# A change to a kernel

A Trainium2 kernel in raw Bass. Each change is traced through the code before it is run; then its result is given, and at the end why.

## The inputs

From the reference program:

~~~python
kernel_name = 'mk_gnn_ffn_d2_gnn_r8_d0b781'
~~~

The reference program's inputs, by name, type and shape:

~~~text
x: float32 [2500, 256]
src: int32 [80000]
dst: int32 [80000]
edge_type_8: int32 [80000]
L0_gnn_basis: float32 [4, 256, 256]
L0_gnn_comp: float32 [8, 4]
L0_gnn_loop_weight: float32 [256, 256]
L0_gnn_bias_param: float32 [256]
L0_ffn_attention_mask: float32 [8, 1, 1, 512]
L0_ffn_wr: float32 [256, 1]
L0_ffn_br: float32 [1]
L0_ffn_w1: float32 [256, 1024]
L0_ffn_b1: float32 [1024]
L0_ffn_w2: float32 [1024, 256]
L0_ffn_b2: float32 [256]
L1_gnn_g0: float32 [256]
L1_gnn_b0: float32 [256]
L1_gnn_W1a: float32 [256, 256]
L1_gnn_b1a: float32 [256]
L1_gnn_g1: float32 [256]
L1_gnn_bt1: float32 [256]
L1_gnn_W1b: float32 [256, 256]
L1_gnn_b1b: float32 [256]
L1_gnn_W2a: float32 [256, 256]
L1_gnn_b2a: float32 [256]
L1_gnn_g2: float32 [256]
L1_gnn_bt2: float32 [256]
L1_gnn_W2b: float32 [256, 256]
L1_gnn_b2b: float32 [256]
L1_ffn_sW1: float32 [256, 256]
L1_ffn_sb1: float32 [256]
L1_ffn_sW2: float32 [256, 128]
L1_ffn_sb2: float32 [128]
L1_ffn_sW3: float32 [128, 256]
L1_ffn_sb3: float32 [256]
L1_ffn_eW1: float32 [4, 256, 128]
L1_ffn_eb1: float32 [4, 128]
L1_ffn_eW2: float32 [4, 128, 64]
L1_ffn_eb2: float32 [4, 64]
L1_ffn_eW3: float32 [4, 64, 256]
L1_ffn_eb3: float32 [4, 256]
L1_ffn_gW: float32 [256, 4]
L1_ffn_gb: float32 [4]
~~~

## The kernel

This version passes the check below. Parts that the changes do not touch are left out, as marked.

~~~python
from contextlib import ExitStack
import concourse.bass as bass
from concourse import mybir
F32 = mybir.dt.float32
BF16 = mybir.dt.bfloat16
I32 = mybir.dt.int32
U16 = mybir.dt.uint16
ALU = mybir.AluOpType
ACT = mybir.ActivationFunctionType
AX = mybir.AxisListType.X
P = 128
N = 2500
D = 256
KD = D // P
E = 80000
TP = 125
NT = N // TP
TG = 4
G = NT // TG
GN = TP * TG
CH = E // P
CJ = CH // TP
U = 4
PAD = CH + 2 * U
R = 8
NB = 4
H = 1024
HM = H // P
KEEP = 1249
EPS = 1e-5
NE = 4
EH1, EH2 = 128, 64
FAR = 4096.0
PARTS = 3
EXACT = 254.0
AB = 5
TB = 8
BLOCKS = [(0, 8), (8, 16), (16, 20)]
class Count:
    def __init__(self, sem):
        self.sem, self.base, self.k, self.reg, self.per = sem, 0, 0, None, 0
    def step(self, ins):
        ins.then_inc(self.sem, 1)
        self.k += 1
        return self.at(self.k)
    def at(self, k):
        return self.base + k if self.reg is None else self.reg * self.per + (self.base + k)
    def enter(self, reg, per):
        self.base, self.k, self.reg, self.per = self.base + self.k, 0, reg, per
    def leave(self, trips):
        assert self.k == self.per, (self.k, self.per)
        self.base, self.k, self.reg = self.base + trips * self.per, 0, None
def gnn_ffn_kernel(nc, a, out, h_table, x_table):
    with ExitStack() as ctx:
        def sb(name, shape, dt=F32):
            return ctx.enter_context(nc.sbuf_tensor(name, shape, dt))
        def sem(name):
            return ctx.enter_context(nc.semaphore(name))
        bank = [ctx.enter_context(nc.psum_tensor(f"bank{i}", [P, 512], F32)) for i in range(8)]
        bank16 = [b[:, :].bitcast(BF16) for b in bank]
        class Area:
            def __init__(self, name, words):
                self.t, self.words, self.n = sb(name, [P, words]), words, 0
            def take(self, words, parts=P, dt=None):
                v = self.t[0:parts, self.n:self.n + words]
                self.n += words
                assert self.n <= self.words, (self.n, self.words)
                return v if dt is None else v.bitcast(dt)
            def anew(self, at=0):
                self.n = at
                return self
        NH = N // 2
        X = sb("X", [TP, NT, D])
        adj = Area("adj", NT * NH)
# ... lines 75 to 80 left out
        zeros = sb("zeros", [P, P], BF16)
        node_no = sb("node_no", [P, NT * P], U16)
# ... lines 83 to 87 left out
        earlier = sb("earlier", [TP, TG * NE * NE])
        src_of = sb("src_of", [P, PAD], I32)
        dst_of = sb("dst_of", [P, PAD])
        rng = sb("rng", [1, 2 * NT], I32)
        slot = sb("slot", [P, U], I32)
        stats = sb("stats", [TP, TG, 6])
        mv = sb("mv", [TP, TG, 2])
# ... lines 95 to 126 left out
        near = adj.take(CH, NT)
        chunk_no = adj.take(CH, NT)
        bias_row = adj.take(D, 1)
        nrm = low.anew(4100).take(TG * D, TP).rearrange("p (t d) -> p t d", t=TG)
        hot_src = rows.anew().take(U * NH, P, BF16).rearrange("p (u n) -> p u n", u=U)
        mid.anew()
        abf = mid.take(NH, TP, BF16)
        over_junk = mid.take(NH, TP, BF16)
        msg = mid.take(U * D).rearrange("p (u d) -> p u d", u=U)
        onehot = mid.take(U * P).rearrange("p (u n) -> p u n", u=U)
        hot16 = mid.take(U * P // 2, P, BF16).rearrange("p (u n) -> p u n", u=U)
        hrow_of = mid.take(PAD, P, I32)
        agg = low.anew().take(NT * D, TP).rearrange("p (t d) -> p t d", t=NT)
        AT = adj.anew().take(NT * NH, TP, BF16).rearrange("p (t n) -> p t n", t=NT)
        at_flat = adj.anew().take(NT * NH, TP, BF16)
        XT = rows.anew().take(KD * N).rearrange("p (k n) -> p k n", k=KD)
        mid.anew()
        WB = mid.take(N)
# ... lines 145 to 153 left out
        Y = rows.anew().take(NT * D, TP).rearrange("p (t d) -> p t d", t=NT)
        Ys = mid.anew().take(PARTS * NT * D // 2, TP, BF16).rearrange("p (s t d) -> p s t d", s=PARTS, t=NT)
        ZT = mid.anew().take(KD * N).rearrange("p (k n) -> p k n", k=KD)
# ... lines 157 to 186 left out
        consts = sem("consts")
# ... lines 188 to 190 left out
        spread_ok, spread_bc, lohi_ok, lohi_t, rng_ok = (sem(n) for n in (
            "spread_ok", "spread_bc", "lohi_ok", "lohi_t", "rng_ok"))
# ... lines 193 to 196 left out
        hst_dma = [sem(f"hst_dma{i}") for i in range(2)]
        used, hot, slot_ok = sem("used"), sem("hot"), sem("slot_ok")
        gathered = [sem(f"gathered{u}") for u in range(U)]
        tile_sum, tile_read, a_read, over_ok, at_t, at_ev, at_ok = (sem(n) for n in (
            "tile_sum", "tile_read", "a_read", "over_ok", "at_t", "at_ev", "at_ok"))
        split_a, split_d, u_mm, u_act, u_dve = (sem(n) for n in ("split_a", "split_d", "u_mm", "u_act", "u_dve"))
        over_max_ok, over_mm, flag_ok = sem("over_max_ok"), sem("over_mm"), sem("flag_ok")
        few_table, few_dma, few_slot, few_used, few_made, few_sum, few_read, few_t, few_ev, few_xt = (sem(n) for n in (
# ... lines 205 to 207 left out
        f1, f1e, f2, f2e = sem("f1"), sem("f1e"), sem("f2"), sem("f2e")
# ... lines 209 to 215 left out
        LN = {"stage0": 0, "stage1": 1, "stage2": 2, "stage3": 3}
        @block.sync
        def _(sp):
            def node_dma(dst, src, lo, hi, s):
                sp.dma_start(dst(0, lo), src(0, lo)).then_inc(s, 16)
                sp.dma_start(dst(lo, hi), src(lo, hi)).then_inc(s, 16)
# ... lines 222 to 243 left out
            sp.sem_inc(table_ok, 1)
            sp.wait_ge(at_ok, 1)
            sp.dma_start(w1, a["L0_ffn_w1"].rearrange("(k p) n -> p k n", p=P)).then_inc(ld_ffn, 16)
            sp.dma_start(w2, a["L0_ffn_w2"].rearrange("(k p) n -> p k n", p=P)).then_inc(ld_ffn, 16)
            sp.dma_start(b2_row, a["L0_ffn_b2"].unsqueeze(0)).then_inc(ld_ffn, 16)
            sp.wait_ge(f2e, 2 + NT)
            for i, name in enumerate(("L1_gnn_W1a", "L1_gnn_W1b", "L1_gnn_W2a", "L1_gnn_W2b")):
                sp.dma_start(gw[:, i, :, :], a[name].rearrange("(k p) n -> p k n", p=P)).then_inc(ld_gin, 16)
            for dst, name in ((b1b_row, "L1_gnn_b1b"), (b2b_row, "L1_gnn_b2b")):
                sp.dma_start(dst, a[name].unsqueeze(0)).then_inc(ld_gin, 16)
            sp.wait_ge(flag_ok, 1)
            inexact = sp.value_load(flag[0:1, 0:1], min_val=0, max_val=1)
# ... lines 256 to 282 left out
        def _(pool):
            pool.memset(ident[:, :], 0.0).then_inc(consts, 1)
            pool.memset(ones[:, :], 1.0).then_inc(consts, 1)
            pool.memset(zeros[:, :], 0.0).then_inc(consts, 1)
            pool.memset(m_exact[:, :], -EXACT).then_inc(consts, 1)
            pool.memset(half[:, :], -0.5).then_inc(consts, 1)
            pool.memset(tri[:, :], 1.0).then_inc(consts, 1)
            pool.memset(earlier[:, :], 1.0).then_inc(consts, 1)
            pool.memset(dst_of[:, CH:PAD], -1.0).then_inc(consts, 1)
            pool.memset(src_of[:, CH:PAD], 0).then_inc(consts, 1)
            pool.memset(hrow_of[:, CH:PAD], 0).then_inc(consts, 1)
            pool.iota(node_no[:, :], pattern=[[1, NT * P]], base=0, channel_multiplier=0,
                      allow_small_or_imprecise_dtypes=True).then_inc(consts, 1)
            pool.iota(chunk_no, pattern=[[1, CH]], base=0, channel_multiplier=0,
                      allow_small_or_imprecise_dtypes=True).then_inc(consts, 1)
            pool.iota(tile_lo[:, :], pattern=[[1, 1]], base=0, channel_multiplier=TP,
                      allow_small_or_imprecise_dtypes=True).then_inc(consts, 1)
            pool.iota(tile_hi[:, :], pattern=[[1, 1]], base=TP, channel_multiplier=TP,
                      allow_small_or_imprecise_dtypes=True).then_inc(consts, 1)
            pool.wait_ge(consts, 14)
            pool.affine_select(out=ident[:, :], in_=ident[:, :], compare_op=ALU.not_equal, fill=1.0,
                               base=0, pattern=[[-1, P]], channel_multiplier=1).then_inc(consts, 1)
            pool.affine_select(out=tri[:, :], in_=tri[:, :], compare_op=ALU.is_gt, fill=0.0,
                               base=0, pattern=[[-1, TP]], channel_multiplier=1).then_inc(consts, 1)
            pool.affine_select(out=earlier[:, :].rearrange("p (t e j) -> p t e j", t=TG, e=NE),
                               in_=earlier[:, :].rearrange("p (t e j) -> p t e j", t=TG, e=NE),
                               compare_op=ALU.is_gt, fill=0.0, base=0,
                               pattern=[[0, TG], [1, NE], [-1, NE]], channel_multiplier=0).then_inc(consts, 1)
            def col(dst, name, **kw):
                pool.dma_start(dst, a[name].rearrange("(m p) -> p m", **kw)).then_inc(ld_small, 16)
# ... lines 313 to 322 left out
            def ln_root(g, ln):
                pool.wait_ge(ln_var, g + (ln * G + 1))
                pool.tensor_tensor(rstd[:, :], veps[:, :], half[0:TP, 0:TG], ALU.pow).then_inc(ln_rstd, 1)
# ... lines 326 to 328 left out
            pool.reg_mov(sent, 0)
            pool.wait_ge(rng_ok, 1)
            with pool.Fori(0, NT) as t:
                first = pool.value_load(rng[0:1, bass.ds(t, 1)], min_val=0, max_val=CH - 1)
                end = pool.value_load(rng[0:1, bass.ds(t + NT, 1)], min_val=1, max_val=CH + U)
                with pool.Fori(first, end, U) as c:
                    n = pool.snap(sent, min_val=0, max_val=NT * PAD)
                    for u in range(U):
                        pool.wait_ge(slot_ok, n + (u + 1))
                        pool.sem_inc(pool_passed, 1)
                        pool.wait_ge(table_ok, 1)
                        pool.indirect_dma_start(msg[:, u, :], None, h_table,
                                                bass.IndirectOffsetOnAxis(slot[:, u:u + 1], 0)).then_inc(gathered[u], 16)
                    pool.reg_add(sent, sent, U)
            with pool.Fori(0, G) as g:
# ... lines 344 to 354 left out
            for times in range(3):
# ... lines 356 to 359 left out
                with pool.If(inexact > 0):
                    pool.wait_ge(few_table, 1 + times)
                    with pool.Fori(0, NT) as t:
                        first = pool.value_load(rng[0:1, bass.ds(t, 1)], min_val=0, max_val=CH - 1)
                        end = pool.value_load(rng[0:1, bass.ds(t + NT, 1)], min_val=1, max_val=CH + U)
                        with pool.Fori(first, end, U) as c:
                            n = pool.snap(sent, min_val=0, max_val=2 * NT * PAD)
                            for u in range(U):
                                pool.wait_ge(few_slot, n + (u + 1))
                                pool.sem_inc(pool_passed, 1)
                                pool.wait_ge(few_table, 1 + times)
                                pool.indirect_dma_start(few_msg[:, u, :], None, x_table,
                                                        bass.IndirectOffsetOnAxis(slot[:, u:u + 1], 0)).then_inc(few_landed[u], 16)
                            pool.reg_add(sent, sent, U)
            pool.wait_ge(ld_moe, 16 * 10)
# ... lines 375 to 379 left out
        def _(dve):
            order = Count(dve_order)
            def link(ins):
                dve.wait_ge(dve_order, order.step(ins))
# ... lines 384 to 387 left out
            nc.vector.scalar_tensor_tensor(out=edge_f[:, 1, :], in0=edge_f[:, 0, :], scalar=float(R),
                                           in1=edge_f[:, 1, :], op0=ALU.mult, op1=ALU.add).then_inc(edges_f, 1)
            targets = edge_f[:, 2, :].rearrange("p (j e) -> p j e", j=CJ)
            order.step(nc.vector.tensor_reduce(cmax[:, 0, :], targets, AX, ALU.max))
            link(nc.vector.tensor_reduce(cmax[:, 1, :], targets, AX, ALU.min))
            dve.wait_ge(consts, 17)
            order.step(nc.vector.tensor_copy(ident16[:, :], ident[:, :]))
            for i in range(2):
                nc.vector.tensor_tensor(
                    spread[:, i, :].rearrange("p (q j) -> p q j", j=CJ),
                    ident[0:TP, 0:TP].unsqueeze(2).to_broadcast([TP, TP, CJ]),
                    cmax[:, i, :].unsqueeze(1).to_broadcast([TP, TP, CJ]), ALU.mult).then_inc(spread_ok, 1)
            for i, dst in enumerate((src_of, hrow_of, dst_of)):
                dve.wait_ge(edges_t, i + 1)
                v = dst[:, 0:CH].rearrange("p (q j) -> p j q", j=CJ)
                nc.vector.tensor_copy(v[:, 0:4, :], bank[2 * i][:, 0:4 * TP].rearrange("p (j q) -> p j q", j=4)).then_inc(edges_ev, 1)
                nc.vector.tensor_copy(v[:, 4, :], bank[2 * i + 1][:, 0:TP]).then_inc(edges_ev, 1)
            for i, (limit, op, far, red) in enumerate(((tile_lo, ALU.is_lt, FAR, ALU.min), (tile_hi, ALU.is_ge, -FAR, ALU.max))):
# ... lines 406 to 414 left out
            nc.vector.scalar_tensor_tensor(out=lohi[:, 1:2], in0=lohi[:, 0:1], scalar=float(U + 1), in1=lohi[:, 1:2],
                                           op0=ALU.add, op1=ALU.max).then_inc(lohi_ok, 1)
            dve.wait_ge(lohi_t, 1)
            dve.wait_ge(edges_ev, 6)
            nc.vector.tensor_copy(rng[:, :], bank[2][0:1, 0:2 * NT]).then_inc(rng_ok, 1)
            dve.wait_ge(ld_w0, 64)
            for b in range(NB):
                for r in range(R):
# ... lines 423 to 426 left out
                    else:
                        dve.wait_ge(dve_order, order.at(order.k - R + 1))
                        order.step(nc.vector.scalar_tensor_tensor(out=w, in0=basis[:, b, :, :], scalar=c, in1=w,
                                                                  op0=ALU.mult, op1=ALU.add))
            dve.wait_ge(dve_order, order.at(order.k))
            dve.sem_inc(w0_ok, 1)
            def layernorm(g, ln):
                for j in range(TG):
                    s = order.step(nc.vector.bn_stats(stats[:, j, :], X[:, bass.ds(g * TG + j, 1), :].rearrange("p a d -> p (a d)")))
                dve.wait_ge(dve_order, s)
                dve.sem_inc(dve_passed, 1)
                for j in range(TG):
                    s = order.step(nc.vector.bn_aggr(mv[:, j, :], stats[:, j, :]))
                dve.wait_ge(dve_order, s)
                nc.vector.tensor_scalar(veps[:, :], mv[:, :, 1], EPS, None, ALU.add).then_inc(ln_var, 1)
                dve.wait_ge(ln_rstd, g + (ln * G + 1))
                dve.wait_ge(ln_t, g + (ln * G + 1))
                if ln == 3:
                    dve.wait_ge(ln_kept, 1 + 2 * G)
                elif ln:
                    dve.wait_ge(ln_kept, g + ((ln - 1) * G + 1))
                for j in range(TG):
                    nc.vector.tensor_scalar(nrm[:, j, :], X[:, bass.ds(g * TG + j, 1), :].rearrange("p a d -> p (a d)"),
                                            mv[:, j, 0:1], rstd[:, j:j + 1], ALU.subtract, ALU.mult).then_inc(ln_nrm, 1)
            dve.wait_ge(ld_x, 32)
            LN_STEPS = 2 * TG
            with dve.Fori(0, G) as g:
                order.enter(g, LN_STEPS)
                layernorm(g, 0)
                for j in range(TG):
# ... lines 457 to 461 left out
                    xt = X[:, bass.ds(g * TG + j, 1), :].rearrange("p a d -> p (a d)")
                    nc.vector.tensor_tensor(xt, xt, bank[6][0:TP, 0:D], ALU.add).then_inc(h_dve, 1)
            order.leave(G)
            made = dve.alloc_register("made")
            dve.reg_mov(made, 0)
            dve.wait_ge(rng_ok, 1)
            with dve.Fori(0, NT) as t:
                first = dve.value_load(rng[0:1, bass.ds(t, 1)], min_val=0, max_val=CH - 1)
                end = dve.value_load(rng[0:1, bass.ds(t + NT, 1)], min_val=1, max_val=CH + U)
                with dve.Fori(first, end, U) as c:
                    n = dve.snap(made, min_val=0, max_val=NT * PAD)
                    for u in range(U):
                        dve.wait_ge(used, n + (u + 1))
                        nc.vector.tensor_copy(slot[:, u:u + 1], hrow_of[:, bass.ds(c + u, 1)]).then_inc(slot_ok, 1)
                        targets = node_no[:, bass.ds(t * TP, P)]
                        nc.vector.tensor_scalar(hot16[:, u, :], targets, dst_of[:, bass.ds(c + u, 1)], None, ALU.is_equal).then_inc(hot, 1)
                        nc.vector.tensor_scalar(hot_src[:, u, :], node_no[:, 0:N], src_of[:, bass.ds(c + u, 1)], None, ALU.is_equal).then_inc(hot, 1)
                        nc.vector.tensor_scalar(onehot[:, u, :], targets, dst_of[:, bass.ds(c + u, 1)], None, ALU.is_equal).then_inc(hot, 1)
                    dve.reg_add(made, made, U)
            dve.wait_ge(h_dve, 3 + 3 * NT)
            dve.wait_ge(tile_read, 1 + NT)
            link(nc.vector.tensor_tensor(X[:, :, :], X[:, :, :], agg, ALU.add))
            dve.wait_ge(at_ev, 2 + len(BLOCKS) * NT)
            step = N + TP
            own = at_flat[:, 0:(NT - 1) * step].rearrange("p (t q) -> p t q", q=step)[:, :, 0:TP]
            last = at_flat[:, (NT - 1) * step:NT * N]
            nc.vector.tensor_tensor(own, own, ident16[0:TP, 0:TP].unsqueeze(1).to_broadcast([TP, NT - 1, TP]), ALU.add).then_inc(at_ok, 1)
            nc.vector.tensor_tensor(last, last, ident16[0:TP, 0:TP], ALU.add).then_inc(at_ok, 1)
            dve.wait_ge(over_ok, 1 + NT)
            nc.vector.tensor_reduce(over_max[:, :], over[:, :], AX, ALU.max).then_inc(over_max_ok, 1)
            dve.wait_ge(over_mm, 1)
# ... lines 493 to 511 left out
            for t in range(NT):
# ... lines 513 to 520 left out
                if t:
                    dve.wait_ge(dve_order, order.at(order.k - 2))
                s = order.step(nc.vector.scalar_tensor_tensor(out=rank_tri, in0=WB[0:TP, at:at + TP], scalar=w,
                                                              in1=tri[:, :], op0=ALU.is_equal, op1=ALU.mult,
# ... lines 525 to 529 left out
                                                op0=ALU.is_lt, op1=ALU.mult))
            with dve.Fori(0, G) as g:
                for j in range(TG):
                    dve.wait_ge(f2, g * TG + (j + 1))
                    xt = X[:, bass.ds(g * TG + j, 1), :].rearrange("p a d -> p (a d)")
                    nc.vector.scalar_tensor_tensor(out=xt, in0=bank[4 + j % 2][0:TP, 0:D],
                                                   scalar=gate_w[:, bass.ds(g * TG + j, 1)], in1=xt,
                                                   op0=ALU.mult, op1=ALU.add).then_inc(f2e, 1)
            dve.wait_ge(f2e, 2 + NT)
            with dve.Fori(0, G) as g:
                order.enter(g, LN_STEPS)
                layernorm(g, 2)
# ... lines 542 to 546 left out
            def bn_affine(i_gamma, i_beta, times):
                for k in range(KD):
                    s = order.step(nc.vector.bn_aggr(bn_mv[:, k, :], bn_st[:, k, :, :].rearrange("p g s -> p (g s)")))
                dve.wait_ge(dve_order, s)
                nc.vector.tensor_scalar(bn_ve[:, :], bn_mv[:, :, 1], EPS, None, ALU.add).then_inc(bn_ve_ok, 1)
                dve.wait_ge(bn_rs_ok, times)
                link(nc.vector.tensor_tensor(bn_sc[:, :], bn_rs[:, :], gin_col[:, i_gamma, :], ALU.mult))
                link(nc.vector.tensor_tensor(bn_ms[:, :], bn_mv[:, :, 0], bn_sc[:, :], ALU.mult))
                link(nc.vector.tensor_tensor(bn_bi[:, :], gin_col[:, i_beta, :], bn_ms[:, :], ALU.subtract))
# ... lines 556 to 564 left out
            for h, (lo, hi) in enumerate(((0, NT // 2), (NT // 2, NT))):
                link(nc.vector.tensor_tensor(Y[:, lo:hi, :], Y[:, lo:hi, :],
                                             bn_row[:, 0:D].unsqueeze(1).to_broadcast([TP, NT // 2, D]), ALU.mult))
                nc.vector.tensor_tensor(Y[:, lo:hi, :], Y[:, lo:hi, :],
                                        bn_row[:, D:2 * D].unsqueeze(1).to_broadcast([TP, NT // 2, D]), ALU.add).then_inc(y_ok, 1)
            dve.wait_ge(y_ok, 2)
            for layer in range(2):
                with dve.If(inexact > 0):
                    dve.wait_ge(at_ok, 2)
                    with dve.Fori(0, NT) as t:
                        first = dve.value_load(rng[0:1, bass.ds(t, 1)], min_val=0, max_val=CH - 1)
                        end = dve.value_load(rng[0:1, bass.ds(t + NT, 1)], min_val=1, max_val=CH + U)
                        with dve.Fori(first, end, U) as c:
                            n = dve.snap(made, min_val=0, max_val=2 * NT * PAD)
                            for u in range(U):
                                dve.wait_ge(few_used, n + (u + 1))
                                nc.vector.tensor_copy(slot[:, u:u + 1], src_of[:, bass.ds(c + u, 1)]).then_inc(few_slot, 1)
                                nc.vector.tensor_scalar(few_hot[:, u, :], node_no[:, bass.ds(t * TP, P)],
                                                        dst_of[:, bass.ds(c + u, 1)], None, ALU.is_equal).then_inc(few_made, 1)
                            dve.reg_add(made, made, U)
                        dve.wait_ge(few_sum, t + (layer * NT + 1))
                        dve.wait_ge(few_t, t + (layer * NT + 1))
                        yt = Y[:, bass.ds(t, 1), :].rearrange("p a d -> p (a d)")
                        nc.vector.tensor_tensor(few_tile, yt, bank[0][0:TP, 0:D], ALU.add).then_inc(few_read, 1)
                with dve.Else():
                    for h in range(2):
# ... lines 591 to 619 left out
            def v3(i):
                return small[:, i, :].rearrange("p (t e) -> p t e", t=TG)
            def over_e(col):
                return col.unsqueeze(2).to_broadcast([TP, TG, NE])
# ... lines 624 to 664 left out
        def _(act):
            def ln_copy(g, ln, dst):
                act.wait_ge(ln_t, g + (ln * G + 2))
                for k in range(KD):
                    nc.scalar.activation(dst(k), bank[k][:, 0:GN], ACT.Copy).then_inc(ln_ev, 1)
            with act.Fori(0, G) as g:
                ln_copy(g, 0, lambda k: pT0[:, k, :])
                for j in range(TG):
                    act.wait_ge(hst_free, g * TG + (j + 1))
                    for b in (0, 1):
                        act.wait_ge(h_mm, g * (5 * TG) + (5 * j + b + 1))
                        nc.scalar.activation(hst[:, j % 2, b * 512:(b + 1) * 512], bank[2 + b][0:TP, :], ACT.Copy).then_inc(h_act, 1)
            act.wait_ge(consts, 17)
            with act.Fori(0, NT) as t:
                act.wait_ge(tile_sum, t + 1)
                nc.scalar.activation(agg[:, bass.ds(t, 1), :].rearrange("p a d -> p (a d)"), bank[0][0:TP, 0:D], ACT.Copy).then_inc(tile_read, 1)
                act.wait_ge(at_t, t * len(BLOCKS) + 1)
                act.wait_ge(over_ok, t + 1)
                for i in range(AB):
                    nc.scalar.activation(abf[:, i * GN:(i + 1) * GN], bank[1 + i][0:TP, 0:GN], ACT.Copy).then_inc(a_read, 1)
                act.wait_ge(a_read, t * AB + 2 * AB)
                nc.scalar.activation(over_junk, abf, ACT.Relu, bias=m_exact[0:TP, :],
                                     accum_out=over[:, bass.ds(t, 1)]).then_inc(over_ok, 1)
                for b, (lo, hi) in enumerate(BLOCKS):
                    act.wait_ge(at_t, t * len(BLOCKS) + (b + 2))
                    nc.scalar.activation(AT[:, lo:hi, bass.ds(t * TP, TP)],
                                         bank16[6 + b % 2][0:TP, :].rearrange("p (s n) -> p s n", n=P)[:, 0:hi - lo, 0:TP],
                                         ACT.Copy).then_inc(at_ev, 1)
            act.wait_ge(ld_small, 16 * 15)
            with act.Fori(0, G) as g:
# ... lines 695 to 765 left out
        def _(pe):
# ... lines 767 to 774 left out
            pe.sem_inc(hst_free, 2)
            pe.sem_inc(tile_read, 1)
            pe.sem_inc(f1e, 4)
            pe.sem_inc(f2e, 2)
            pe.sem_inc(c1e, KD)
            pe.sem_inc(c2e, 2)
            pe.sem_inc(a_read, AB)
            pe.sem_inc(over_ok, 1)
            pe.sem_inc(at_t, 1)
            pe.sem_inc(at_ev, 2)
# ... lines 785 to 789 left out
            pe.sem_inc(wb_ok, 1)
            pe.wait_ge(consts, 17)
            pe.wait_ge(edges_f, 1)
            for i in range(3):
# ... lines 794 to 810 left out
            def ln_transposes(g, ln, ev_before):
                pe.wait_ge(ln_nrm, g * TG + (ln * NT + TG))
                if ev_before is not None:
                    pe.wait_ge(ln_ev, ev_before)
                for k in range(KD):
                    for j in range(TG):
                        last = nc.tensor.transpose(bank[k][:, j * TP:(j + 1) * TP], nrm[:, j, k * P:(k + 1) * P], ident[0:TP, 0:TP])
                last.then_inc(ln_t, 1)
# ... lines 819 to 836 left out
            pe.reg_mov(summed, 1)
            landed = pe.alloc_register("landed")
            pe.reg_mov(landed, 16)
            def chunks(t, start):
                n = pe.snap(summed, min_val=1, max_val=NT * PAD)
                l = pe.snap(landed, min_val=16, max_val=16 * NT * PAD)
                for u in range(U):
                    new = start and u == 0
                    pe.wait_ge(hot, (n - 1) * 3 + (3 * u + 2))
                    for i in range(AB):
                        if new:
                            pe.wait_ge(a_read, t * AB + (i + 1))
                        mm(bank[1 + i][:, 0:GN], hot16[:, u, :], hot_src[:, u, i * GN:(i + 1) * GN],
                           start=new, stop=True, skip_group_check=True)
                    if new:
                        pe.wait_ge(tile_read, t + 1)
                    pe.wait_ge(hot, (n - 1) * 3 + (3 * u + 3))
                    pe.wait_ge(gathered[u], l)
                    mm(bank[0][:, 0:D], onehot[:, u, :], msg[:, u, :], start=new, stop=True,
                       skip_group_check=True).then_inc(used, 1)
                pe.reg_add(summed, summed, U)
                pe.reg_add(landed, landed, 16)
            def transpose_rows(t):
                pe.wait_ge(a_read, t * AB + 2 * AB)
                for b, (lo, hi) in enumerate(BLOCKS):
                    pe.wait_ge(at_ev, t * len(BLOCKS) + (b + 1))
                    for s in range(lo, hi):
                        last = nc.tensor.transpose(bank16[6 + b % 2][0:TP, (s - lo) * P:(s - lo) * P + TP],
                                                   abf[:, s * TP:(s + 1) * TP], ident16[0:TP, 0:TP])
                    last.then_inc(at_t, 1)
            def tile(t, before):
                first = pe.value_load(rng[0:1, bass.ds(t, 1)], min_val=0, max_val=CH - 1)
                end = pe.value_load(rng[0:1, bass.ds(t + NT, 1)], min_val=1, max_val=CH + U)
                chunks(t, True)
                if before:
                    transpose_rows(t - 1)
                with pe.Fori(first + U, end, U):
                    chunks(t, False)
                mm(bank[0][:, 0:2], zeros[:, :], zeros[:, 0:2], start=False, stop=True, skip_group_check=True).then_inc(tile_sum, 1)
            pe.wait_ge(h_act, 2 + 2 * NT)
            pe.wait_ge(h_dve, 3 + 3 * NT)
# ... lines 878 to 881 left out
            pe.wait_ge(over_max_ok, 1)
            pe.wait_ge(at_ev, 2 + len(BLOCKS) * NT)
            mm(bank[7][0:1, 0:1], over_max[:, :], ones[0:TP, 0:1], start=True, stop=True).then_inc(over_mm, 1)
            pe.wait_ge(flag_ok, 1)
            inexact = pe.value_load(flag[0:1, 0:1], min_val=0, max_val=1)
# ... lines 887 to 899 left out
            with pe.Fori(0, G) as g:
# ... lines 901 to 905 left out
                    last.then_inc(f1, 1)
                pe.wait_ge(f1e, g * HM + (HM + 4))
                for j in range(TG):
                    pe.wait_ge(f2e, g * TG + (j + 1))
                    o = bank[4 + j % 2][0:TP, 0:D]
                    for m in range(HM):
                        mm(o, hT[:, m, j * TP:(j + 1) * TP], w2[:, m, :], start=(m == 0), stop=False)
                    mm(o, ones[0:1, 0:TP], b2_row, start=False, stop=True).then_inc(f2, 1)
            with pe.Fori(0, G) as g:
                ln_transposes(g, 2, g * KD + 2 * KD * G)
# ... lines 916 to 919 left out
            pe.wait_ge(ld_gin, 96)
            for layer in range(2):
                def few_round(new):
                    n = pe.snap(summed, min_val=1, max_val=2 * NT * PAD)
                    l = pe.snap(landed, min_val=16, max_val=2 * 16 * NT * PAD)
                    for u in range(U):
                        pe.wait_ge(few_made, n + u)
                        pe.wait_ge(few_landed[u], l)
                        mm(bank[0][:, 0:D], few_hot[:, u, :], few_msg[:, u, :], start=new and u == 0, stop=True,
                           skip_group_check=True).then_inc(few_used, 1)
                    pe.reg_add(summed, summed, U)
                    pe.reg_add(landed, landed, 16)
                with pe.If(inexact > 0):
                    pe.wait_ge(ln_ev, 3 * KD * G)
                    with pe.Fori(0, NT) as t:
                        first = pe.value_load(rng[0:1, bass.ds(t, 1)], min_val=0, max_val=CH - 1)
                        end = pe.value_load(rng[0:1, bass.ds(t + NT, 1)], min_val=1, max_val=CH + U)
                        pe.wait_ge(few_read, t + (layer * NT + 1))
                        few_round(True)
                        with pe.Fori(first + U, end, U):
                            few_round(False)
                        mm(bank[0][:, 0:2], zeros[:, :], zeros[:, 0:2], start=False, stop=True,
                           skip_group_check=True).then_inc(few_sum, 1)
                        pe.wait_ge(few_read, t + (layer * NT + 2))
                        pe.wait_ge(few_ev, t + (layer * NT + 1))
# ... lines 945 to 952 left out
                        def neighbours(s, start):
                            for part in range(PARTS):
                                for i in range(AB):
                                    if start and part == 0 and f == 1 and i >= 3:
                                        pe.wait_ge(u_act, layer * 6 + 1)
                                        pe.wait_ge(u_dve, layer * 4 + 1)
                                    w = Ys[:, part, bass.ds(s, 1), f * P:(f + 1) * P].rearrange("p a n -> p (a n)")
                                    v = AT[:, bass.ds(s, 1), i * GN:(i + 1) * GN].rearrange("p a n -> p (a n)")
                                    last = mm(bank[(5 * f + i) % 8][:, 0:GN], w, v, start=start and part == 0, stop=True,
                                              skip_group_check=True)
                            last.then_inc(u_mm, 1)
# ... lines 964 to 1020 left out
GATE_STEPS = 15
_INS = ["x", "src", "dst", "edge_type_8", "L0_gnn_basis", "L0_gnn_comp", "L0_gnn_loop_weight", "L0_gnn_bias_param",
# ... lines 1023 to 1027 left out
def kernel(**inputs):
# ... lines 1029 to 1034 left out
    for name in _INS:
        v = _np.ascontiguousarray(inputs[name])
        arrays[f"in_{name}"] = v
        args[name] = nc.dram_tensor(f"in_{name}", v.shape, _mybir.dt.from_np(v.dtype), kind="ExternalInput").ap()
    out = nc.dram_tensor("out_dram", (N, D), _mybir.dt.float32, kind="ExternalOutput").ap()
    h_table = nc.dram_tensor("h_table", (N * R, D), _mybir.dt.float32, kind="Internal").ap()
    x_table = nc.dram_tensor("x_table", (N, D), _mybir.dt.float32, kind="Internal").ap()
# ... lines 1042 to 1045 left out
~~~

## The check

Each version is built for the chip and then run in the instruction-level simulator with its race detector on. The run must end, and the outputs must be finite and agree with the reference within bounds. A version can fail by a data race, a semaphore race, a deadlock, NaN or inf, wrong values, a read of memory that it has not written, or a refusal by the build. The simulator fills memory that was never written with NaN and refuses most reads of bytes that still belong to an earlier tile. The race detector takes semaphore waits and drains, with what follows from them, as order. Queue order serves between TensorE's matmuls and transposes, except in the row-tile case below; on another engine it does not order a compute instruction's write after an earlier compute instruction's read, whatever the distance. It also counts as data races, when nothing orders them, two engines on one PSUM bank and 32-partition quadrant, reads included; two matmuls from different row tiles of one tiling mode into one bank and quadrant; and two Pool instructions in which different Q7 cores both read or both write the same 16 partitions, the cores being counted from each operand's start partition. A wait on an engine's compute instruction covers its earlier compute instructions. Most reads of SBUF or PSUM bytes last written under another tensor's name are refused, padding included.

## Change 1, to the kernel above

~~~diff
--- before.py
+++ after.py
@@ -21,7 +21,8 @@
 CH = E // P
 CJ = CH // TP
 U = 4
-PAD = CH + 2 * U
+PRE = U
+PAD = PRE + CH + 2 * U
 R = 8
 NB = 4
 H = 1024
@@ -33,6 +34,7 @@
 FAR = 4096.0
 PARTS = 3
 EXACT = 254.0
+AB_ACT, AB_DVE = (0, 2, 4), (1, 3)
 AB = 5
 TB = 8
 BLOCKS = [(0, 8), (8, 16), (16, 20)]
@@ -88,7 +90,7 @@
         earlier = sb("earlier", [TP, TG * NE * NE])
         src_of = sb("src_of", [P, PAD], I32)
         dst_of = sb("dst_of", [P, PAD])
-        rng = sb("rng", [1, 2 * NT], I32)
+        rng = sb("rng", [1, 3 * NT], I32)
         slot = sb("slot", [P, U], I32)
         stats = sb("stats", [TP, TG, 6])
         mv = sb("mv", [TP, TG, 2])
@@ -127,6 +129,7 @@
         near = adj.take(CH, NT)
         chunk_no = adj.take(CH, NT)
         bias_row = adj.take(D, 1)
+        lo_row = adj.take(2 * NT, 1)
         nrm = low.anew(4100).take(TG * D, TP).rearrange("p (t d) -> p t d", t=TG)
         hot_src = rows.anew().take(U * NH, P, BF16).rearrange("p (u n) -> p u n", u=U)
         mid.anew()
@@ -197,8 +200,8 @@
         hst_dma = [sem(f"hst_dma{i}") for i in range(2)]
         used, hot, slot_ok = sem("used"), sem("hot"), sem("slot_ok")
         gathered = [sem(f"gathered{u}") for u in range(U)]
-        tile_sum, tile_read, a_read, over_ok, at_t, at_ev, at_ok = (sem(n) for n in (
-            "tile_sum", "tile_read", "a_read", "over_ok", "at_t", "at_ev", "at_ok"))
+        tile_sum, tile_read, a_act, a_dve, over_ok, at_t, at_ev, at_ok = (sem(n) for n in (
+            "tile_sum", "tile_read", "a_act", "a_dve", "over_ok", "at_t", "at_ev", "at_ok"))
         split_a, split_d, u_mm, u_act, u_dve = (sem(n) for n in ("split_a", "split_d", "u_mm", "u_act", "u_dve"))
         over_max_ok, over_mm, flag_ok = sem("over_max_ok"), sem("over_mm"), sem("flag_ok")
         few_table, few_dma, few_slot, few_used, few_made, few_sum, few_read, few_t, few_ev, few_xt = (sem(n) for n in (
@@ -246,7 +249,7 @@
             sp.dma_start(w1, a["L0_ffn_w1"].rearrange("(k p) n -> p k n", p=P)).then_inc(ld_ffn, 16)
             sp.dma_start(w2, a["L0_ffn_w2"].rearrange("(k p) n -> p k n", p=P)).then_inc(ld_ffn, 16)
             sp.dma_start(b2_row, a["L0_ffn_b2"].unsqueeze(0)).then_inc(ld_ffn, 16)
-            sp.wait_ge(f2e, 2 + NT)
+            sp.wait_ge(f2e, 4 + NT)
             for i, name in enumerate(("L1_gnn_W1a", "L1_gnn_W1b", "L1_gnn_W2a", "L1_gnn_W2b")):
                 sp.dma_start(gw[:, i, :, :], a[name].rearrange("(k p) n -> p k n", p=P)).then_inc(ld_gin, 16)
             for dst, name in ((b1b_row, "L1_gnn_b1b"), (b2b_row, "L1_gnn_b2b")):
@@ -288,9 +291,9 @@
             pool.memset(half[:, :], -0.5).then_inc(consts, 1)
             pool.memset(tri[:, :], 1.0).then_inc(consts, 1)
             pool.memset(earlier[:, :], 1.0).then_inc(consts, 1)
-            pool.memset(dst_of[:, CH:PAD], -1.0).then_inc(consts, 1)
-            pool.memset(src_of[:, CH:PAD], 0).then_inc(consts, 1)
-            pool.memset(hrow_of[:, CH:PAD], 0).then_inc(consts, 1)
+            pool.memset(dst_of[:, :], -1.0).then_inc(consts, 1)
+            pool.memset(src_of[:, :], 0).then_inc(consts, 1)
+            pool.memset(hrow_of[:, :], 0).then_inc(consts, 1)
             pool.iota(node_no[:, :], pattern=[[1, NT * P]], base=0, channel_multiplier=0,
                       allow_small_or_imprecise_dtypes=True).then_inc(consts, 1)
             pool.iota(chunk_no, pattern=[[1, CH]], base=0, channel_multiplier=0,
@@ -329,8 +332,8 @@
             pool.reg_mov(sent, 0)
             pool.wait_ge(rng_ok, 1)
             with pool.Fori(0, NT) as t:
-                first = pool.value_load(rng[0:1, bass.ds(t, 1)], min_val=0, max_val=CH - 1)
-                end = pool.value_load(rng[0:1, bass.ds(t + NT, 1)], min_val=1, max_val=CH + U)
+                first = pool.value_load(rng[0:1, bass.ds(t, 1)], min_val=1, max_val=PRE + CH - 1)
+                end = pool.value_load(rng[0:1, bass.ds(t + NT, 1)], min_val=PRE + 1, max_val=PRE + CH + U)
                 with pool.Fori(first, end, U) as c:
                     n = pool.snap(sent, min_val=0, max_val=NT * PAD)
                     for u in range(U):
@@ -360,10 +363,10 @@
                 with pool.If(inexact > 0):
                     pool.wait_ge(few_table, 1 + times)
                     with pool.Fori(0, NT) as t:
-                        first = pool.value_load(rng[0:1, bass.ds(t, 1)], min_val=0, max_val=CH - 1)
-                        end = pool.value_load(rng[0:1, bass.ds(t + NT, 1)], min_val=1, max_val=CH + U)
+                        first = pool.value_load(rng[0:1, bass.ds(t, 1)], min_val=1, max_val=PRE + CH - 1)
+                        end = pool.value_load(rng[0:1, bass.ds(t + NT, 1)], min_val=PRE + 1, max_val=PRE + CH + U)
                         with pool.Fori(first, end, U) as c:
-                            n = pool.snap(sent, min_val=0, max_val=2 * NT * PAD)
+                            n = pool.snap(sent, min_val=0, max_val=4 * NT * PAD)
                             for u in range(U):
                                 pool.wait_ge(few_slot, n + (u + 1))
                                 pool.sem_inc(pool_passed, 1)
@@ -399,7 +402,7 @@
                     cmax[:, i, :].unsqueeze(1).to_broadcast([TP, TP, CJ]), ALU.mult).then_inc(spread_ok, 1)
             for i, dst in enumerate((src_of, hrow_of, dst_of)):
                 dve.wait_ge(edges_t, i + 1)
-                v = dst[:, 0:CH].rearrange("p (q j) -> p j q", j=CJ)
+                v = dst[:, PRE:PRE + CH].rearrange("p (q j) -> p j q", j=CJ)
                 nc.vector.tensor_copy(v[:, 0:4, :], bank[2 * i][:, 0:4 * TP].rearrange("p (j q) -> p j q", j=4)).then_inc(edges_ev, 1)
                 nc.vector.tensor_copy(v[:, 4, :], bank[2 * i + 1][:, 0:TP]).then_inc(edges_ev, 1)
             for i, (limit, op, far, red) in enumerate(((tile_lo, ALU.is_lt, FAR, ALU.min), (tile_hi, ALU.is_ge, -FAR, ALU.max))):
@@ -416,7 +419,13 @@
                                            op0=ALU.add, op1=ALU.max).then_inc(lohi_ok, 1)
             dve.wait_ge(lohi_t, 1)
             dve.wait_ge(edges_ev, 6)
-            nc.vector.tensor_copy(rng[:, :], bank[2][0:1, 0:2 * NT]).then_inc(rng_ok, 1)
+            link(nc.vector.tensor_copy(lo_row, bank[2][0:1, 0:2 * NT]))
+            firsts, ends, skips = (rng[:, i * NT:(i + 1) * NT] for i in range(3))
+            link(nc.vector.tensor_tensor(skips, lo_row[:, 0:NT], lo_row[:, NT:2 * NT], ALU.subtract))
+            link(nc.vector.tensor_scalar(skips, skips, U - 1, None, ALU.bitwise_and))
+            order.step(nc.vector.tensor_scalar(ends, lo_row[:, NT:2 * NT], float(PRE), None, ALU.add))
+            link(nc.vector.tensor_scalar(firsts, lo_row[:, 0:NT], float(PRE), None, ALU.add))
+            nc.vector.tensor_tensor(firsts, firsts, skips, ALU.subtract).then_inc(rng_ok, 1)
             dve.wait_ge(ld_w0, 64)
             for b in range(NB):
                 for r in range(R):
@@ -465,19 +474,35 @@
             made = dve.alloc_register("made")
             dve.reg_mov(made, 0)
             dve.wait_ge(rng_ok, 1)
-            with dve.Fori(0, NT) as t:
-                first = dve.value_load(rng[0:1, bass.ds(t, 1)], min_val=0, max_val=CH - 1)
-                end = dve.value_load(rng[0:1, bass.ds(t + NT, 1)], min_val=1, max_val=CH + U)
-                with dve.Fori(first, end, U) as c:
-                    n = dve.snap(made, min_val=0, max_val=NT * PAD)
-                    for u in range(U):
-                        dve.wait_ge(used, n + (u + 1))
-                        nc.vector.tensor_copy(slot[:, u:u + 1], hrow_of[:, bass.ds(c + u, 1)]).then_inc(slot_ok, 1)
-                        targets = node_no[:, bass.ds(t * TP, P)]
-                        nc.vector.tensor_scalar(hot16[:, u, :], targets, dst_of[:, bass.ds(c + u, 1)], None, ALU.is_equal).then_inc(hot, 1)
-                        nc.vector.tensor_scalar(hot_src[:, u, :], node_no[:, 0:N], src_of[:, bass.ds(c + u, 1)], None, ALU.is_equal).then_inc(hot, 1)
-                        nc.vector.tensor_scalar(onehot[:, u, :], targets, dst_of[:, bass.ds(c + u, 1)], None, ALU.is_equal).then_inc(hot, 1)
-                    dve.reg_add(made, made, U)
+            def hots(t, col, offset):
+                n = dve.snap(made, min_val=0, max_val=NT * PAD)
+                for u in range(U):
+                    c = col + (u + offset) % U
+                    dve.wait_ge(used, n + (u + 1))
+                    nc.vector.tensor_copy(slot[:, u:u + 1], hrow_of[:, bass.ds(c, 1)]).then_inc(slot_ok, 1)
+                    targets = node_no[:, bass.ds(t * TP, P)]
+                    nc.vector.tensor_scalar(hot16[:, u, :], targets, dst_of[:, bass.ds(c, 1)], None, ALU.is_equal).then_inc(hot, 1)
+                    nc.vector.tensor_scalar(hot_src[:, u, :], node_no[:, 0:N], src_of[:, bass.ds(c, 1)], None, ALU.is_equal).then_inc(hot, 1)
+                    nc.vector.tensor_scalar(onehot[:, u, :], targets, dst_of[:, bass.ds(c, 1)], None, ALU.is_equal).then_inc(hot, 1)
+                dve.reg_add(made, made, U)
+            def read_rows(t):
+                dve.wait_ge(tile_sum, t + 1)
+                dve.wait_ge(at_t, t * len(BLOCKS) + 1)
+                dve.wait_ge(over_ok, t + 1)
+                for i in AB_DVE:
+                    nc.vector.tensor_copy(abf[:, i * GN:(i + 1) * GN], bank[1 + i][0:TP, 0:GN]).then_inc(a_dve, 1)
+            def hot_tile(t, before):
+                first = dve.value_load(rng[0:1, bass.ds(t, 1)], min_val=1, max_val=PRE + CH - 1)
+                end = dve.value_load(rng[0:1, bass.ds(t + NT, 1)], min_val=PRE + 1, max_val=PRE + CH + U)
+                hots(t, first, U - 1)
+                if before:
+                    read_rows(t - 1)
+                with dve.Fori(first + U, end, U) as c:
+                    hots(t, c, 0)
+            hot_tile(0, False)
+            with dve.Fori(1, NT) as t:
+                hot_tile(t, True)
+            read_rows(NT - 1)
             dve.wait_ge(h_dve, 3 + 3 * NT)
             dve.wait_ge(tile_read, 1 + NT)
             link(nc.vector.tensor_tensor(X[:, :, :], X[:, :, :], agg, ALU.add))
@@ -530,12 +555,12 @@
                                                 op0=ALU.is_lt, op1=ALU.mult))
             with dve.Fori(0, G) as g:
                 for j in range(TG):
-                    dve.wait_ge(f2, g * TG + (j + 1))
+                    dve.wait_ge(f2, g * TG + (2 * (j // 2) + 2))
                     xt = X[:, bass.ds(g * TG + j, 1), :].rearrange("p a d -> p (a d)")
-                    nc.vector.scalar_tensor_tensor(out=xt, in0=bank[4 + j % 2][0:TP, 0:D],
+                    nc.vector.scalar_tensor_tensor(out=xt, in0=bank[4 + j // 2][0:TP, j % 2 * D:(j % 2 + 1) * D],
                                                    scalar=gate_w[:, bass.ds(g * TG + j, 1)], in1=xt,
                                                    op0=ALU.mult, op1=ALU.add).then_inc(f2e, 1)
-            dve.wait_ge(f2e, 2 + NT)
+            dve.wait_ge(f2e, 4 + NT)
             with dve.Fori(0, G) as g:
                 order.enter(g, LN_STEPS)
                 layernorm(g, 2)
@@ -572,10 +597,10 @@
                 with dve.If(inexact > 0):
                     dve.wait_ge(at_ok, 2)
                     with dve.Fori(0, NT) as t:
-                        first = dve.value_load(rng[0:1, bass.ds(t, 1)], min_val=0, max_val=CH - 1)
-                        end = dve.value_load(rng[0:1, bass.ds(t + NT, 1)], min_val=1, max_val=CH + U)
+                        first = dve.value_load(rng[0:1, bass.ds(t, 1)], min_val=1, max_val=PRE + CH - 1)
+                        end = dve.value_load(rng[0:1, bass.ds(t + NT, 1)], min_val=PRE + 1, max_val=PRE + CH + U)
                         with dve.Fori(first, end, U) as c:
-                            n = dve.snap(made, min_val=0, max_val=2 * NT * PAD)
+                            n = dve.snap(made, min_val=0, max_val=4 * NT * PAD)
                             for u in range(U):
                                 dve.wait_ge(few_used, n + (u + 1))
                                 nc.vector.tensor_copy(slot[:, u:u + 1], src_of[:, bass.ds(c + u, 1)]).then_inc(few_slot, 1)
@@ -677,12 +702,14 @@
             act.wait_ge(consts, 17)
             with act.Fori(0, NT) as t:
                 act.wait_ge(tile_sum, t + 1)
-                nc.scalar.activation(agg[:, bass.ds(t, 1), :].rearrange("p a d -> p (a d)"), bank[0][0:TP, 0:D], ACT.Copy).then_inc(tile_read, 1)
                 act.wait_ge(at_t, t * len(BLOCKS) + 1)
                 act.wait_ge(over_ok, t + 1)
-                for i in range(AB):
-                    nc.scalar.activation(abf[:, i * GN:(i + 1) * GN], bank[1 + i][0:TP, 0:GN], ACT.Copy).then_inc(a_read, 1)
-                act.wait_ge(a_read, t * AB + 2 * AB)
+                for i in AB_ACT:
+                    nc.scalar.activation(abf[:, i * GN:(i + 1) * GN], bank[1 + i][0:TP, 0:GN], ACT.Copy).then_inc(a_act, 1)
+                    if i == 0:
+                        nc.scalar.activation(agg[:, bass.ds(t, 1), :].rearrange("p a d -> p (a d)"), bank[0][0:TP, 0:D], ACT.Copy).then_inc(tile_read, 1)
+                act.wait_ge(a_act, t * 3 + 6)
+                act.wait_ge(a_dve, t * 2 + 4)
                 nc.scalar.activation(over_junk, abf, ACT.Relu, bias=m_exact[0:TP, :],
                                      accum_out=over[:, bass.ds(t, 1)]).then_inc(over_ok, 1)
                 for b, (lo, hi) in enumerate(BLOCKS):
@@ -775,10 +802,11 @@
             pe.sem_inc(hst_free, 2)
             pe.sem_inc(tile_read, 1)
             pe.sem_inc(f1e, 4)
-            pe.sem_inc(f2e, 2)
+            pe.sem_inc(f2e, 4)
             pe.sem_inc(c1e, KD)
             pe.sem_inc(c2e, 2)
-            pe.sem_inc(a_read, AB)
+            pe.sem_inc(a_act, 3)
+            pe.sem_inc(a_dve, 2)
             pe.sem_inc(over_ok, 1)
             pe.sem_inc(at_t, 1)
             pe.sem_inc(at_ev, 2)
@@ -837,27 +865,31 @@
             pe.reg_mov(summed, 1)
             landed = pe.alloc_register("landed")
             pe.reg_mov(landed, 16)
-            def chunks(t, start):
-                n = pe.snap(summed, min_val=1, max_val=NT * PAD)
-                l = pe.snap(landed, min_val=16, max_val=16 * NT * PAD)
-                for u in range(U):
-                    new = start and u == 0
-                    pe.wait_ge(hot, (n - 1) * 3 + (3 * u + 2))
-                    for i in range(AB):
-                        if new:
-                            pe.wait_ge(a_read, t * AB + (i + 1))
-                        mm(bank[1 + i][:, 0:GN], hot16[:, u, :], hot_src[:, u, i * GN:(i + 1) * GN],
-                           start=new, stop=True, skip_group_check=True)
+            def chunk(t, u, n, l, new=False):
+                pe.wait_ge(hot, (n - 1) * 3 + (3 * u + 2))
+                for i in range(AB):
                     if new:
-                        pe.wait_ge(tile_read, t + 1)
-                    pe.wait_ge(hot, (n - 1) * 3 + (3 * u + 3))
-                    pe.wait_ge(gathered[u], l)
-                    mm(bank[0][:, 0:D], onehot[:, u, :], msg[:, u, :], start=new, stop=True,
-                       skip_group_check=True).then_inc(used, 1)
+                        if i in AB_ACT:
+                            pe.wait_ge(a_act, t * 3 + (AB_ACT.index(i) + 1))
+                        else:
+                            pe.wait_ge(a_dve, t * 2 + (AB_DVE.index(i) + 1))
+                    mm(bank[1 + i][:, 0:GN], hot16[:, u, :], hot_src[:, u, i * GN:(i + 1) * GN],
+                       start=new, stop=True, skip_group_check=True)
+                if new:
+                    pe.wait_ge(tile_read, t + 1)
+                pe.wait_ge(hot, (n - 1) * 3 + (3 * u + 3))
+                pe.wait_ge(gathered[u], l)
+                mm(bank[0][:, 0:D], onehot[:, u, :], msg[:, u, :], start=new, stop=True,
+                   skip_group_check=True).then_inc(used, 1)
+            def counters():
+                return (pe.snap(summed, min_val=1, max_val=4 * NT * PAD),
+                        pe.snap(landed, min_val=16, max_val=4 * 16 * NT * PAD))
+            def count_round():
                 pe.reg_add(summed, summed, U)
                 pe.reg_add(landed, landed, 16)
             def transpose_rows(t):
-                pe.wait_ge(a_read, t * AB + 2 * AB)
+                pe.wait_ge(a_act, t * 3 + 6)
+                pe.wait_ge(a_dve, t * 2 + 4)
                 for b, (lo, hi) in enumerate(BLOCKS):
                     pe.wait_ge(at_ev, t * len(BLOCKS) + (b + 1))
                     for s in range(lo, hi):
@@ -865,13 +897,26 @@
                                                    abf[:, s * TP:(s + 1) * TP], ident16[0:TP, 0:TP])
                     last.then_inc(at_t, 1)
             def tile(t, before):
-                first = pe.value_load(rng[0:1, bass.ds(t, 1)], min_val=0, max_val=CH - 1)
-                end = pe.value_load(rng[0:1, bass.ds(t + NT, 1)], min_val=1, max_val=CH + U)
-                chunks(t, True)
+                first = pe.value_load(rng[0:1, bass.ds(t, 1)], min_val=1, max_val=PRE + CH - 1)
+                end = pe.value_load(rng[0:1, bass.ds(t + NT, 1)], min_val=PRE + 1, max_val=PRE + CH + U)
+                skip = pe.value_load(rng[0:1, bass.ds(t + 2 * NT, 1)], min_val=0, max_val=U - 1)
+                n, l = counters()
+                chunk(t, 0, n, l, new=True)
+                for u in range(1, U):
+                    with pe.If(skip < u):
+                        chunk(t, u, n, l)
+                    with pe.Else():
+                        pe.wait_ge(hot, (n - 1) * 3 + (3 * u + 3))
+                        pe.wait_ge(gathered[u], l)
+                        mm(bank[0][:, 0:2], zeros[:, :], zeros[:, 0:2], start=False, stop=True, skip_group_check=True).then_inc(used, 1)
+                count_round()
                 if before:
                     transpose_rows(t - 1)
                 with pe.Fori(first + U, end, U):
-                    chunks(t, False)
+                    n, l = counters()
+                    for u in range(U):
+                        chunk(t, u, n, l)
+                    count_round()
                 mm(bank[0][:, 0:2], zeros[:, :], zeros[:, 0:2], start=False, stop=True, skip_group_check=True).then_inc(tile_sum, 1)
             pe.wait_ge(h_act, 2 + 2 * NT)
             pe.wait_ge(h_dve, 3 + 3 * NT)
@@ -906,8 +951,8 @@
                     last.then_inc(f1, 1)
                 pe.wait_ge(f1e, g * HM + (HM + 4))
                 for j in range(TG):
-                    pe.wait_ge(f2e, g * TG + (j + 1))
-                    o = bank[4 + j % 2][0:TP, 0:D]
+                    pe.wait_ge(f2e, g * TG + (2 * (j // 2) + 2))
+                    o = bank[4 + j // 2][0:TP, j % 2 * D:(j % 2 + 1) * D]
                     for m in range(HM):
                         mm(o, hT[:, m, j * TP:(j + 1) * TP], w2[:, m, :], start=(m == 0), stop=False)
                     mm(o, ones[0:1, 0:TP], b2_row, start=False, stop=True).then_inc(f2, 1)
@@ -920,8 +965,8 @@
             pe.wait_ge(ld_gin, 96)
             for layer in range(2):
                 def few_round(new):
-                    n = pe.snap(summed, min_val=1, max_val=2 * NT * PAD)
-                    l = pe.snap(landed, min_val=16, max_val=2 * 16 * NT * PAD)
+                    n = pe.snap(summed, min_val=1, max_val=4 * NT * PAD)
+                    l = pe.snap(landed, min_val=16, max_val=4 * 16 * NT * PAD)
                     for u in range(U):
                         pe.wait_ge(few_made, n + u)
                         pe.wait_ge(few_landed[u], l)
@@ -932,8 +977,8 @@
                 with pe.If(inexact > 0):
                     pe.wait_ge(ln_ev, 3 * KD * G)
                     with pe.Fori(0, NT) as t:
-                        first = pe.value_load(rng[0:1, bass.ds(t, 1)], min_val=0, max_val=CH - 1)
-                        end = pe.value_load(rng[0:1, bass.ds(t + NT, 1)], min_val=1, max_val=CH + U)
+                        first = pe.value_load(rng[0:1, bass.ds(t, 1)], min_val=1, max_val=PRE + CH - 1)
+                        end = pe.value_load(rng[0:1, bass.ds(t + NT, 1)], min_val=PRE + 1, max_val=PRE + CH + U)
                         pe.wait_ge(few_read, t + (layer * NT + 1))
                         few_round(True)
                         with pe.Fori(first + U, end, U):
~~~

### Trace

1. Hunks in order.
- `PRE = U`, `PAD = PRE + CH + 2 * U`: 633 becomes 637; `src_of`, `dst_of`, `hrow_of` grow by 4 words.
- `AB_ACT, AB_DVE`: banks 1, 3, 5 for ScalarE; banks 2, 4 for VectorE.
- `rng` grows from 40 to 60 words; `lo_row`, 40 words in `adj`, is new.
- `a_read` becomes `a_act` and `a_dve`.
- The `f2e` thresholds on sync and VectorE go from 2 + NT to 4 + NT.
- Pool memsets cover whole index tensors; the loop bounds shift by PRE.
- The edge evacuation goes to columns 4 to 628.
- The `rng` calculation becomes six VectorE instructions.
- `hots`, `read_rows` and `hot_tile` replace the VectorE loop.
- The FFN second matmul puts two tiles in each of banks 4 and 5.
- ACT copies three of five row blocks, with `agg` after the first.
- PE gets new seeds, `chunk`, a skip branch, and new waits.

2. Index layout. CH = 80000/128 = 625, CJ = 5. The view `dst[:, PRE:PRE + CH]` is 625 wide, so the (q j) split remains 125 by 5. Columns 0..3 and 629..636 hold the Pool fill. Could the full memset land after VectorE's copy? VectorE executes `dve.wait_ge(consts, 17)` before the evacuation, and those three memsets are among the counted increments, whose number is unchanged. Ordered. `hrow_of` lies in `mid`; whether the wider early memset meets an older view cannot be read here. From the printed layout, `hrow_of` ends at 1250/2*2... that sum needs care: `take(NH)` counts words, so 1250+1250+1024+512+256+637 = 4929 words, under the 7680 words that `Ys` takes from `mid`.

3. `lo_row` follows `bias_row` in `adj`, a bump allocation with 25000 words in all. Its writer is the copy out of bank 2, linked before its first read. AT overwrites `adj` only after `tile_sum`, which depends on later VectorE increments, so `lo_row` is already dead.

4. `rng` arithmetic. Take lo = 30, end = 67: `skips` = -37, int32. `bitwise_and` with 3 gives -37 & 3 = 3. The Trainium skill (DVE scalar operands, raw-bit mode) states that bit operations are exact on the 32-bit lane and an immediate is raw there; the immediate here is the integer `U - 1`. Then `ends` = 71, `firsts` = 34, then 31. 71 - 31 = 40, a multiple of 4. Is each read-after-write covered? Copy linked; subtract linked; and linked; `ends` only stepped, but the following linked `firsts` covers it; the final subtract reads linked values and carries `rng_ok`. Its wait on any engine covers all three columns. Smallest first: 0 + 4 - 3 = 1, matching `min_val=1`. At most 628. The end is at most CH - 1 + 5 + 4 = 633, matching the bound.

5. Later use of `order`: `order.at(order.k - R + 1)` is relative to k, so four extra steps shift it consistently.

6. Bounds of `bass.ds(c, 1)`: in the first round 628 + 3 = 631; in the loop at most 632 + 3 = 635, below 637. At least eight columns remain, since `lohi` forces end ≥ lo + 5 and rounding gives 8; thus the `first + U` loop runs at least once.

7. Skip mapping. `hots(t, first, U - 1)` uses columns first+3, first+0, first+1, first+2 for u = 0..3. With skip = 3, columns +0..+2 precede lo, so u = 1, 2, 3 must be dropped: `skip < u` is 3<1, 3<2, 3<3, all false. With skip = 1: u=1 false, u=2 and 3 true; only +0 dropped. With skip = 0 all run. The accumulator start falls on column +3, always real. Do undropped junk columns in the inexact path add anything? They precede the first chunk reaching this tile, or hold -1, so `is_equal` gives zeros in the tile's rows.

8. Else branch. PE waits hot = (n-1)*3+3u+3 and `gathered[u]` before the zero matmul on bank 0 increments `used`. Thus VectorE cannot refill slot u or the one-hots before Pool's gather has landed. The zero matmul follows the new chunk on the same PE queue, which passed `tile_read`. It adds 0 to two columns already started. All engines count the same rounds, so `summed`, `made`, `sent` and `landed` agree.

9. PE guards on banks 1..5. Seeds are `a_act` 3, `a_dve` 2. Tile 0: waits 1, 2, 3 and 1, 2 pass on seeds. Tile 1: bank 1 waits 4 = seed 3 + first ACT read of tile 0; bank 2 waits `a_dve` 3; bank 3 waits 5; bank 4 waits 4; bank 5 waits 6. Tile 19: bank 5 waits 60 = 3 + 57, 19 reads of three. Every bank is released by its own reader. ACT on 1, 3, 5 and VectorE on 2, 4 never share a bank.

10. `abf`. For tile t both writers wait `at_t` ≥ 3t+1 (seed 1 plus three blocks per earlier tile, so transposes are finished) and `over_ok` ≥ t+1 (the preceding Relu). The Relu waits `a_act` 3t+6 and `a_dve` 2t+4, all of tile t. `transpose_rows` waits the same. VectorE's new write to the `mid` bytes comes after `tile_sum`, which goes through PE waits on VectorE's later `hot` increments; earlier VectorE reads are covered.

11. Is there a cycle? PE ends tile 0 without needing `read_rows(0)`. VectorE makes the first round of tile 1; its `used` waits are for tile 0's last round, complete. Then `read_rows(0)` needs `tile_sum` 1, `at_t` 1, `over_ok` 1: met. ACT reads banks 1, 0, 3, 5, then waits `a_dve` 4, produced. PE tile 1 proceeds, then transposes tile 0. At tile 2, `read_rows(1)` needs `at_t` 4, reached by that transpose before `tile_sum` 2, and `over_ok` 2, from ACT's Relu, which does not wait on VectorE beyond `a_dve` 4. The last `read_rows(19)` follows the loop and needs `tile_sum` 20, `at_t` 58, `over_ok` 20; the transposes of tile 18 lie within PE's tile 19. No cycle.

12. Moved `agg` copy: the bank 0 read follows `tile_sum`; PE's next write waits `tile_read` t+1. PE reaches that wait after its row matmuls, which need only other readers; ACT does the copy second. Closed.

13. FFN. Banks 4 and 5, halves of 256 fp32, 2 KiB total per bank. Tile j=1's start clears the written bits of the whole bank, but j=0's group has stopped and only its data matters; the PSUM page says only bits are cleared. VectorE waits `f2` 4g+2 before j=0 and j=1, so PE is done with bank 4 before any read. PE waits `f2e` 4g+2 with seed 4: at g=1, 6 = 4 + both bank 4 reads. For bank 5, 8. The totals 4+20 = 24 match both changed waits. PE's first writes at g=0 pass on seeds, 2 and 4.

14. Row blocks copied by VectorE from fp32 PSUM into bf16 SBUF are legal; counts above the exact range still feed the `over` flag. Any left-out user of the old names cannot be judged.

15. Weighing: counts, banks, bounds and wait graph close. The riskiest new access is VectorE's `abf` write and bank 2/4 read, closed by `act.wait_ge(a_dve, t * 2 + 4)`, PE's `a_dve` wait, and `read_rows`' three waits. Left over are the early layout of `mid` and the builder's treatment of the integer AND. The forecast is that the version passes.

Verdict before the run: it passes the check (chance of passing: 80 in 100).

### Result

The version passed the check.

## Why change 1 passed

A near version failed with a semaphore race:

~~~text
SemaphoreRace: DVE (I-4630) waits for semaphore $135 used >= 5, which can be met by PE (I-3065) (incremented it to 5) and also by PE (I-3086) (incremented it to 6): on hardware the wait may pass after either.
~~~

From that version to this one:

~~~diff
--- before.py
+++ after.py
@@ -909,5 +909,5 @@
                         pe.wait_ge(hot, (n - 1) * 3 + (3 * u + 3))
                         pe.wait_ge(gathered[u], l)
-                        pe.sem_inc(used, 1)
+                        mm(bank[0][:, 0:2], zeros[:, :], zeros[:, 0:2], start=False, stop=True, skip_group_check=True).then_inc(used, 1)
                 count_round()
                 if before:
~~~

The easiest place to break was the new `pe.Else()` branch. A skipped slot must still raise `used`, which VectorE waits for before it rewrites `slot`, `hot16`, `hot_src` and `onehot`. The passing version attaches that increment to a TensorE instruction: `mm(bank[0][:, 0:2], zeros[:, :], ...).then_inc(used, 1)`.

The near version had `pe.sem_inc(used, 1)` there. Its message says `used >= 5` can be met by PE I-3065 (to 5) and also by I-3086 (to 6). The wait is `dve.wait_ge(used, n + (u + 1))` with n = 4, u = 0. Likely I-3065 is the slot 0 matmul and I-3086 the bare increment for u = 1; that assumes a starting value of 4, whose line is left out.

The Trainium skill (PSUM, engine versus sequencer instructions) gives the rule. A sequencer-only increment waits for earlier instructions to be dispatched, not completed, while an increment on the matmul fires at its completion. The skill's TensorE page adds that matmuls complete in program order. So the zero matmul cannot raise `used` before the slot 0 matmul is done. It adds zeros to two columns that `new=True` already started. On a chip the near version could let VectorE rewrite slot 0 during its matmul (not run).

The trace in hindsight. Step 8 came closest to deciding it. It followed the `Else` waits and put the zero matmul behind the new chunk on PE's queue, but never said why `used` is raised at a matmul's completion rather than by the sequencer. The outcome was right with that reason only partly given.

False: step 5, "four extra steps". Four `link` calls and one `order.step` are added, so it is five; the waits are relative to k, so nothing changes. Loose, not false: step 6, "in the loop at most 632 + 3 = 635". `end - first` is a multiple of 4 and `end` is at most 633, so the last c is at most 629 and the highest column is 632, still inside 637.

The pass settles for the checker step 15's doubts, the early layout of `mid` and the integer AND; it settles neither for the chip. Steps 2 and 14 touched left-out lines and said so.

To carry over. When a branch skips a matmul whose `then_inc` releases a buffer, check that the replacement increment is ordered after the earlier matmuls' increments, as one carried by a later matmul is, or after the waits that those increments meet. A bare `sem_inc` may fire while they are still running.
